# A change to a kernel

A Trainium2 kernel in raw Bass. Each change is traced through the code before it is run; then its result is given, and at the end why.

## The inputs

From the reference program:

~~~python
kernel_name = 'mk_macaron_d1_jaxref_r8_663ae5'
_drawn_inputs = setup_inputs
def setup_inputs(seed: int=0):
    np.random.seed(seed)
    _w = jnp.asarray
    def _L0_attn_setup():
        import jax, jax.numpy as jnp
        import numpy as np
        import math
        DIM_EMB = 128
        DIM_QK = 128
        DIM_V = 128
        NORM_FACT = 1.0 / math.sqrt(DIM_EMB)
        key = jax.random.key(seed)
        k0, k1, k2, k3 = jax.random.split(key, 4)
        x = jax.random.normal(k0, (4, 512, DIM_EMB), dtype=jnp.float32)
        s = 1.0 / math.sqrt(DIM_EMB)
        Wq = jax.random.uniform(k1, (DIM_QK, DIM_EMB), jnp.float32, -s, s)
        Wk = jax.random.uniform(k2, (DIM_QK, DIM_EMB), jnp.float32, -s, s)
        Wv = jax.random.uniform(k3, (DIM_V, DIM_EMB), jnp.float32, -s, s)
        return {'x': x, 'Wq': Wq, 'Wk': Wk, 'Wv': Wv}
    _L0_attn_in = _L0_attn_setup()
    def _L0_ffn_setup():
        import jax, jax.numpy as jnp
        import numpy as np
        TOP_K = 8
        key = jax.random.key(seed)
        ks = jax.random.split(key, 6)
        B, S, D, F, E = (2, 128, 128, 64, 64)
        x = jax.random.normal(ks[0], (B, S, D), dtype=jnp.float32)
        centroids = jax.random.normal(ks[1], (E, D), dtype=jnp.float32) * 0.05
        expert_biases = jnp.zeros((E,), dtype=jnp.float32)
        Ws_up = jax.random.normal(ks[2], (D, F), dtype=jnp.float32) / np.sqrt(D)
        Ws_down = jax.random.normal(ks[3], (F, D), dtype=jnp.float32) / np.sqrt(F)
        W_up = jax.random.normal(ks[4], (E, D, F), dtype=jnp.float32) / np.sqrt(D)
        W_down = jax.random.normal(ks[5], (E, F, D), dtype=jnp.float32) / np.sqrt(F)
        return {'x': x, 'centroids': centroids, 'expert_biases': expert_biases, 'Ws_up': Ws_up, 'Ws_down': Ws_down, 'W_up': W_up, 'W_down': W_down}
    _L0_ffn_in = _L0_ffn_setup()
    _d = {'L0_attn_x': _L0_attn_in['x'], 'L0_attn_Wq': _L0_attn_in['Wq'], 'L0_attn_Wk': _L0_attn_in['Wk'], 'L0_attn_Wv': _L0_attn_in['Wv'], 'L0_ffn_centroids': _L0_ffn_in['centroids'], 'L0_ffn_expert_biases': _L0_ffn_in['expert_biases'], 'L0_ffn_Ws_up': _L0_ffn_in['Ws_up'], 'L0_ffn_Ws_down': _L0_ffn_in['Ws_down'], 'L0_ffn_W_up': _L0_ffn_in['W_up'], 'L0_ffn_W_down': _L0_ffn_in['W_down']}
    _x0 = _d['L0_attn_x']
    _d['L0_attn_x'] = jax.random.normal(jax.random.fold_in(jax.random.key(seed), 1), (1, 2048, 128), dtype=_x0.dtype)
    del _x0
    return _d
def setup_inputs(seed=0):
    import zlib
    import numpy as np
    out = dict(_drawn_inputs(seed))
    spreads = {'L0_ffn_expert_biases': (0.0, 0.1)}
    factors = {}
    for name, (base, spread) in spreads.items():
        noise = np.random.default_rng([zlib.crc32(name.encode()), seed]).standard_normal(out[name].shape)
        drawn = base * np.exp(spread * noise) if base else spread * noise
        out[name] = jnp.asarray(drawn.astype(out[name].dtype))
    for name, factor in factors.items():
        out[name] = (out[name] * factor).astype(out[name].dtype)
    return out
~~~

## The kernel

This version passes the check below. Parts that the changes do not touch are left out, as marked.

~~~python
from contextlib import ExitStack
import concourse.bass as bass
from concourse import mybir
F32 = mybir.dt.float32
F32R = mybir.dt.float32r
ALU = mybir.AluOpType
ACT = mybir.ActivationFunctionType
AX = mybir.AxisListType.X
P = 128
CH = 512
TPC = CH // P
EPS = 1e-5
TOP = 8
LAG = 3
# ... lines 15 to 21 stand in the diff
    T, D = x_d.shape
    E = cent_d.shape[1]
    F = wsup_d.shape[1]
    assert D == P and 2 * F == P and 2 * E == P and T % CH == 0
    NT = T // P
    NCH = T // CH
    PAIRS = E // 2
    UNITS = PAIRS + 1
    NQ = NT // GT
    GW = GT * P
    KB = T // CH
    NORM = 1.0 / float(D) ** 0.5
    NR = 4
    WP = 8
    PW = E * F // WP
    SP = 4
    x_v = x_d.rearrange("(t p) d -> p t d", p=P)
    out_v = out_d.rearrange("(t p) d -> p t d", p=P)
    with ExitStack() as ctx:
        def sb(name, shape, dt=F32, stack=ctx):
            return stack.enter_context(nc.sbuf_tensor(name, shape, dt))
        def sem(name):
            return ctx.enter_context(nc.semaphore(name))
        x = sb("x", [P, NT, D])
        ident = sb("ident", [P, P])
        spread = sb("spread", [P, E], F32R)
        wup = [sb("wup_hi", [P, E * F], F32R), sb("wup_lo", [P, E * F], F32R)]
        wdn = [sb("wdn_hi", [P, PAIRS, D], F32R), sb("wdn_lo", [P, PAIRS, D], F32R)]
        early = ctx.enter_context(ExitStack())
        xnT_b = [sb("xnT_hi_b", [P, 2, CH], F32R, early)]
        xn_b, cwT_b1 = sb("xn_b", [P, TPC, D], F32, early), sb("cwT_b1", [P, CH], F32R, early)
        xnT_b.append(sb("xnT_lo_b", [P, 2, CH], F32R, early))
        biased_b, aff_b = sb("biased_b", [P, TPC, E], F32, early), sb("aff_b", [P, TPC, E], F32, early)
# ... lines 55 to 57 left out
        v = [sb("v_hi", [P, NT, D], F32R), sb("v_lo", [P, NT, D], F32R)]
        SM = E + F + 3 * D
        small = [sb("small_hi", [P, SM], F32R), sb("small_lo", [P, SM], F32R)]
        wsdn = [sb("wsdn_hi", [F, D], F32R), sb("wsdn_lo", [F, D], F32R)]
        bias = sb("bias", [P, E])
        mhalf = sb("mhalf", [P, TPC])
        cen = [s[:, 0:E] for s in small]
        wsup = [s[:, E:E + F] for s in small]
        wq, wk, wv = ([s[:, E + F + i * D:E + F + (i + 1) * D] for s in small] for i in range(3))
        cwT_0 = sb("cwT_0", [P, CH], F32R)
        stat = sb("stat", [P, 2, TPC, 6])
        mv = sb("mv", [P, 2, TPC, 2])
        rs = sb("rs", [P, 2, 4, TPC])
        rec = sb("rec", [P, TPC, E])
        sil = sb("sil", [P, TPC, E])
        rest = sb("rest", [P, TPC, E])
        top = sb("top", [P, TPC, TOP])
        wsum = sb("wsum", [P, 2, TPC])
        cw2 = sb("cw2", [P, TPC, 2 * E])
        ffn = ctx.enter_context(ExitStack())
        xnT_a = [sb("xnT_hi_a", [P, 2, CH], F32R, ffn), sb("xnT_lo_a", [P, 2, CH], F32R, ffn)]
        xn_a, cwT_a1 = sb("xn_a", [P, TPC, D], F32, ffn), sb("cwT_a1", [P, CH], F32R, ffn)
        biased_a, aff_a = sb("biased_a", [P, TPC, E], F32, ffn), sb("aff_a", [P, TPC, E], F32, ffn)
        silu = sb("silu", [P, NS, CH], F32, ffn)
        sel = sb("sel", [P, E, F], F32R, ffn)
        gated = sb("gated", [P, NG, CH], F32, ffn)
        with ExitStack() as first:
            raws = sb("raws", [P, SM], F32, first)
            rawd = sb("rawd", [F, D], F32, first)
        gpart = [sb("gpart_hi", [P, NGP, CH], F32R, ffn), sb("gpart_lo", [P, NGP, CH], F32R, ffn)]
        with ExitStack() as first:
            raw = sb("raw", [P, NR, PW], F32, first)
        x2T = [sb("x2T_hi", [P, CH], F32R, ffn), sb("x2T_lo", [P, CH], F32R, ffn)]
        yT = sb("yT", [P, CH], F32, ffn)
        xn2 = sb("xn2", [P, TPC, D], F32, ffn)
        ffn.close()
        xnT, xn, cwT = [xnT_a, xnT_b], [xn_a, xn_b], [[cwT_0, cwT_a1], [cwT_0, cwT_b1]]
        biased, aff = [biased_a, biased_b], [aff_a, aff_b]
        pT = [sb("pT_hi", [P, 2, NT, GW], F32R), sb("pT_lo", [P, 2, NT, GW], F32R)]
# ... lines 97 to 99 left out
        psums = sb("psums", [P, NT, KB])
        pinv = sb("pinv", [P, 2, GT, 2])
        oT = sb("oT", [P, GW])
        bank = [ctx.enter_context(nc.psum_tensor(f"bank{i}", [P, CH], F32)) for i in range(4)]
        lrow = ctx.enter_context(nc.psum_tensor("lrow", [P, 4 * CH], F32))
        hid = [lrow[:, 0:CH], lrow[:, CH:2 * CH]]
        gate = [lrow[:, 2 * CH:3 * CH], lrow[:, 3 * CH:4 * CH]]
        yacc = [bank[0], bank[1]]
        mp, mq = bank[2], bank[3]
        tb, ob = [bank[2], bank[3]], [bank[0], bank[1]]
        s_x = [sem(f"x_in{c}") for c in range(NCH)]
        s_small, s_bias = sem("small_in"), sem("bias_in")
        s_raw = [sem(f"raw_in{i}") for i in range(NR)]
        s_out = sem("out_stored")
        s_pool = sem("pool_step")
        s_id, s_spread = sem("ident_made"), sem("spread_made")
        s_wh, s_wl = sem("small_hi_made"), sem("small_lo_made")
        s_whi = sem("weight_piece_hi")
        s_w = sem("weight_piece_split")
        s_sel = sem("sel_piece_made")
        s_hid, s_gate = sem("hidden_ready"), sem("gate_ready")
        s_silu, s_gated = sem("silu_done"), sem("gated_done")
        s_ghi, s_glo, s_glop = sem("gated_hi_done"), sem("gated_lo_done_dve"), sem("gated_lo_done_pool")
# ... lines 123 to 137 stand in the diff
        def wait_low(eng, U):
            pool = on_pool(U % UNITS)
            eng.wait_ge(s_glop if pool else s_glo, lows(U, pool))
        def flat(t):
            return t[:, :, :].rearrange("p t d -> p (t d)")
        def low_part(eng, U):
            m = P if U % UNITS else F
            eng.wait_ge(s_ghi, U + 1)
            return eng.tensor_tensor(gpart[1][0:m, U % NGP, :], gated[0:m, U % NG, :],
                                     gpart[0][0:m, U % NGP, :].bitcast(F32), ALU.subtract)
# ... lines 148 to 152 left out
        def _(sp):
            for c in range(NCH):
                sp.dma_start(x[:, c * TPC:(c + 1) * TPC, :], x_v[:, c * TPC:(c + 1) * TPC, :]).then_inc(s_x[c], 16)
                if c == 0:
                    for src, lo, n in ((cent_d, 0, E), (wsup_d, E, F), (wq_d, E + F, D),
                                       (wk_d, E + F + D, D), (wv_d, E + F + 2 * D, D)):
                        sp.dma_start(raws[:, lo:lo + n], src).then_inc(s_small, 16)
                    sp.dma_start(rawd[:, :], wsdn_d).then_inc(s_small, 16)
                    sp.dma_start(bias[:, :], bias_d.partition_broadcast(P)).then_inc(s_bias, 16)
# ... lines 162 to 166 left out
            for c in range(NCH):
                sp.wait_ge(e_x, NCH + c + 1)
                sp.dma_start(out_v[:, c * TPC:(c + 1) * TPC, :], x[:, c * TPC:(c + 1) * TPC, :]).then_inc(s_out, 16)
            sp.wait_ge(s_out, 16 * NCH)
        @block.gpsimd
        def _(pool):
            steps = [0]
            def link(ins):
                steps[0] += 1
                ins.then_inc(s_pool, 1)
                pool.wait_ge(s_pool, steps[0])
            def rstd(k, n, stats, done):
                pool.wait_ge(stats, n + 1)
                ve, y, t, r = (rs[:, k, i, :] for i in range(4))
                link(nc.gpsimd.tensor_scalar(ve, mv[:, k, :, 1], EPS, None, ALU.add))
                link(nc.gpsimd.tensor_tensor(y, ve, mhalf[:, :], ALU.pow))
                link(nc.gpsimd.tensor_tensor(t, y, y, ALU.mult))
                link(nc.gpsimd.tensor_tensor(t, t, ve, ALU.mult))
                link(nc.gpsimd.tensor_scalar(t, t, -0.5, 1.5, ALU.mult, ALU.add))
                nc.gpsimd.tensor_tensor(r, y, t, ALU.mult).then_inc(done, 1)
            def piece_lo(k):
                pool.wait_ge(s_whi, k + 1)
                nc.gpsimd.tensor_tensor(piece(k, 1), raw[:, k % NR, :], piece(k, 0).bitcast(F32), ALU.subtract).then_inc(s_w, 1)
            def weights(n):
                pool.wait_ge(p_sil, n + 1)
                pool.wait_ge(p_top, n + 1)
                link(nc.gpsimd.tensor_tensor(rec[:, :, :], rec[:, :, :], sil[:, :, :], ALU.mult))
                nc.gpsimd.tensor_tensor(rec[:, :, :], rec[:, :, :], rest[:, :, :], ALU.mult).then_inc(p_w, 1)
            def normed_weights(n):
                pool.wait_ge(p_inv, n + 1)
                inv = wsum[:, 1, :].unsqueeze(2).to_broadcast([P, TPC, E])
                link(nc.gpsimd.tensor_tensor(cw2[:, :, 0:E].bitcast(F32R), rec[:, :, :], inv, ALU.mult))
                link(nc.gpsimd.tensor_tensor(rec[:, :, :], rec[:, :, :], inv, ALU.mult))
                nc.gpsimd.tensor_tensor(cw2[:, :, E:2 * E], rec[:, :, :], cw2[:, :, 0:E], ALU.subtract).then_inc(p_cw, 1)
            link(nc.gpsimd.memset(ident[:, :], 0.0))
            nc.gpsimd.affine_select(out=ident[:, :], in_=ident[:, :], compare_op=ALU.not_equal, fill=1.0,
                                    base=0, pattern=[[-1, P]], channel_multiplier=1).then_inc(s_id, 1)
            link(nc.gpsimd.memset(mhalf[:, :], -0.5))
            for f in range(2):
                for c in range(NCH):
                    n = f * NCH + c
                    if c == 0:
                        rstd(0, n, p_st, p_rs)
                        if f == 0:
                            for k in range(NR):
                                piece_lo(k)
                        weights(n)
                        normed_weights(n)
                    for u in range(UNITS):
                        if on_pool(u):
                            low_part(nc.gpsimd, n * UNITS + u).then_inc(s_glop, 1)
# ... lines 218 to 230 stand in the diff
        @block.scalar
        def _(act):
            def silu_unit(u, n):
                U = n * UNITS + u
                m = P if u else F
                act.wait_ge(s_hid, U + 1)
                if U >= NS:
                    act.wait_ge(s_gated, U - NS + 1)
                nc.scalar.activation(silu[0:m, U % NS, :], hid[U % 2][0:m, :], ACT.Silu).then_inc(s_silu, 1)
            def hi_unit(u, n):
                U = n * UNITS + u
                m = P if u else F
# ... lines 243 to 245 left out
                nc.scalar.copy(gpart[0][0:m, U % NGP, :], gated[0:m, U % NG, :]).then_inc(s_ghi, 1)
            def pro_hi(n):
                act.wait_ge(p_xT, n + 1)
                nc.scalar.copy(xnT[n // NCH][0][:, n % 2, :], mp[:, :]).then_inc(p_hi, 1)
            def pro_sil(n):
                act.wait_ge(p_affs, n + 1)
                nc.scalar.activation(sil[:, :, :], aff[n // NCH][:, :, :], ACT.Silu).then_inc(p_sil, 1)
            def pro_cwT(n):
                act.wait_ge(p_cwT, n + 1)
                nc.scalar.copy(cwT[n // NCH][n % 2][:, :], mp[:, :]).then_inc(p_cwr, 1)
            def epi_y(n):
                act.wait_ge(s_down, (n + 1) * UNITS)
                if n:
                    act.wait_ge(e_yT, n)
                nc.scalar.mul(yT[:, :], yacc[n % 2][:, :], 0.5).then_inc(e_y, 1)
            def epi_hi(c):
                act.wait_ge(e_xT, c + 1)
                nc.scalar.copy(x2T[0][:, :], mq[:, :]).then_inc(e_hi, 1)
            def epi_proj_hi(c, k):
# ... lines 265 to 284 stand in the diff
                for c in range(NCH):
                    n = f * NCH + c
                    if c == 0:
# ... lines 288 to 297 stand in the diff
                            piece_hi(NR + u // 2)
# ... lines 299 to 317 stand in the diff
                        if f == 0:
                            epi_hi(c)
                            for k in range(3):
                                epi_proj_hi(c, k)
                if f == 0:
                    def exp_bank(t, j):
                        if j == 0:
                            act.wait_ge(a_mx, t + 1)
                        if t:
                            act.wait_ge(a_t, KB * (t - 1) + j + 1)
                        nc.scalar.activation(prow[:, j * CH:(j + 1) * CH], lrow[:, j * CH:(j + 1) * CH], ACT.Exp,
                                             bias=nmax[:, t % 2:t % 2 + 1], accum_out=psums[:, t, j:j + 1]).then_inc(a_exp, 1)
                    def turn_hi(t, q):
# ... lines 331 to 333 left out
                        nc.scalar.copy(pT[0][:, t // GT % 2, 4 * q:4 * q + 4, t % GT * P:(t % GT + 1) * P],
                                       tb[q % 2][:, :].rearrange("p (k n) -> p k n", n=P)).then_inc(a_thi, 1)
                    def o_copy(g):
# ... lines 337 to 339 left out
                        nc.scalar.copy(oT[:, :], ob[g % 2][:, 0:GW]).then_inc(a_oc, 1)
                    for t in range(NT):
                        if t == T_XT:
                            pro_hi(NCH)
                        exp_bank(t, 0)
                        exp_bank(t, 1)
                        turn_hi(t, 0)
                        exp_bank(t, 2)
                        turn_hi(t, 1)
                        exp_bank(t, 3)
                        turn_hi(t, 2)
# ... lines 351 to 358 stand in the diff
            def link(ins):
                steps[0] += 1
                ins.then_inc(s_dve, 1)
                dve.wait_ge(s_dve, steps[0])
            def gate_unit(u, n):
                U = n * UNITS + u
                dve.wait_ge(s_silu, U + 1)
                if U >= NG:
                    dve.wait_ge(s_ghi, U - NG + 1)
                    wait_low(dve, U - NG)
                if u == 0:
                    nc.vector.tensor_copy(gated[0:F, U % NG, :], silu[0:F, U % NS, :]).then_inc(s_gated, 1)
                    return
                R = n * PAIRS + u - 1
                dve.wait_ge(s_gate, R + 1)
                nc.vector.tensor_tensor(gated[:, U % NG, :], silu[:, U % NS, :], gate[R % 2], ALU.mult).then_inc(s_gated, 1)
# ... lines 375 to 419 stand in the diff
                link(nc.vector.tensor_scalar(wsum[:, 0, :], wsum[:, 0, :], 1e-8, None, ALU.add))
                nc.vector.reciprocal(wsum[:, 1, :], wsum[:, 0, :]).then_inc(p_inv, 1)
            def epi_x(n, c):
                dve.wait_ge(e_yT, n + 1)
                nc.vector.tensor_tensor(x[:, c * TPC:(c + 1) * TPC, :], x[:, c * TPC:(c + 1) * TPC, :],
                                        mq[:, :].rearrange("p (t d) -> p t d", d=D), ALU.add).then_inc(e_x, 1)
            def epi_lo(c):
                dve.wait_ge(e_hi, c + 1)
                nc.vector.tensor_tensor(x2T[1][:, :], mq[:, :], x2T[0][:, :].bitcast(F32), ALU.subtract).then_inc(e_lo, 1)
            def epi_proj_lo(c, k):
# ... lines 430 to 436 stand in the diff
            dve.wait_ge(s_x[0], 16)
            stats(0, 0, p_st)
            dve.wait_ge(s_id, 1)
            nc.vector.tensor_tensor(spread[:, :], ident[:, 0:E], ident[:, E:2 * E], ALU.add).then_inc(s_spread, 1)
            dve.wait_ge(s_wh, 2)
            nc.vector.tensor_tensor(small[1][:, :], raws[:, :], small[0][:, :].bitcast(F32), ALU.subtract).then_inc(s_wl, 1)
            nc.vector.tensor_tensor(wsdn[1][:, :], rawd[:, :], wsdn[0][:, :].bitcast(F32), ALU.subtract).then_inc(s_wl, 1)
            dve.wait_ge(s_bias, 16)
            for f in range(2):
                for c in range(NCH):
                    n = f * NCH + c
                    if c == 0:
# ... lines 449 to 475 stand in the diff
                                epi_x(n - 1, c - 1)
# ... lines 477 to 488 stand in the diff
                        if f == 0:
                            epi_stats(c)
                            normed(1, c, c, xn2, e_rs, e_xn)
                            epi_lo(c)
                            for k in range(3):
                                epi_proj_lo(c, k)
                if f == 0:
                    def turn_lo(t, q):
                        dve.wait_ge(a_thi, 4 * t + q + 1)
                        at = (slice(None), t // GT % 2, slice(4 * q, 4 * q + 4), slice(t % GT * P, (t % GT + 1) * P))
                        nc.vector.tensor_tensor(pT[1][at], tb[q % 2][:, :].rearrange("p (k n) -> p k n", n=P),
                                                pT[0][at].bitcast(F32), ALU.subtract).then_inc(a_tlo, 1)
                    def max_bank(t, j):
                        dve.wait_ge(a_l, KB * t + j + 1)
                        return nc.vector.reduce_max(pmax[:, j:j + 1], lrow[:, j * CH:(j + 1) * CH], AX)
# ... lines 504 to 507 left out
                    def inverse(g):
                        link(nc.vector.tensor_reduce(pinv[:, g % 2, :, 0], psums[:, GT * g:GT * (g + 1), :], AX, ALU.add))
                        link(nc.vector.reciprocal(pinv[:, g % 2, :, 1], pinv[:, g % 2, :, 0]))
                        link(nc.vector.tensor_scalar(pinv[:, g % 2, :, 0], pinv[:, g % 2, :, 1], NORM, None, ALU.mult))
                    def add_o(g):
                        dve.wait_ge(a_oT, g + 1)
                        inverse(g)
                        for i in range(GT):
                            ins = nc.vector.scalar_tensor_tensor(
                                out=x[:, GT * g + i, :], in0=ob[g % 2][:, GW + i * P:GW + (i + 1) * P],
                                scalar=pinv[:, g % 2, i, 0:1], in1=x[:, GT * g + i, :], op0=ALU.mult, op1=ALU.add)
                        ins.then_inc(a_x, 1)
                    for t in range(NT):
                        if t == T_XT:
                            normed(0, NCH, 0, xn[1], p_rs, p_xn)
                        for j in range(KB):
                            if t:
                                turn_lo(t - 1, j)
                            ins = max_bank(t, j)
                        link(ins)
                        row_max(t)
                        if t % GT == 1 and t // GT >= 2:
                            add_o(t // GT - 2)
                        if t == T_XT - 1:
                            stats(0, 0, p_st)
# ... lines 533 to 542 stand in the diff
        @block.tensor
        def _(pe):
            def product(out, a, b):
                nc.tensor.matmul(out, a[0], b[1], start=True, stop=False)
                nc.tensor.matmul(out, a[1], b[0], start=False, stop=False)
                return nc.tensor.matmul(out, a[0], b[0], start=False, stop=True)
            def up(u, n):
                U = n * UNITS + u
                if n == 0 and u and (u - 1) % (PAIRS // WP) == 0:
# ... lines 552 to 555 left out
                product(hid[U % 2][0:P if u else F, :], w, [a[:, n % 2, :] for a in xnT[n // NCH]]).then_inc(s_hid, 1)
                if u:
# ... lines 558 to 560 left out
                    if n % NCH == 0 and (u - 1) % (PAIRS // SP) == 0:
                        pe.wait_ge(s_sel, n // NCH * SP + (u - 1) // (PAIRS // SP) + 1)
                    one = sel[:, 2 * u - 2:2 * u, :].rearrange("p e f -> p (e f)")
                    nc.tensor.matmul(gate[R % 2], one, cwT[n // NCH][n % 2][:, :], start=True, stop=True).then_inc(s_gate, 1)
            def down(u, n):
                U = n * UNITS + u
                m = P if u else F
# ... lines 568 to 578 left out
            def turn(src, ps, done):
                for i in range(TPC):
                    ins = nc.tensor.transpose(ps[:, i * P:(i + 1) * P], src[:, i * P:(i + 1) * P], ident[:, :])
                ins.then_inc(done, 1)
            def pro_xT(n):
                pe.wait_ge(p_xn, n + 1)
                if n:
                    pe.wait_ge(p_cwr, n)
                turn(flat(xn[n // NCH]), mp, p_xT)
            def pro_aff(n):
                pe.wait_ge(p_lo, n + 1)
                for i in range(TPC):
                    ins = product(mp[:, i * E:(i + 1) * E], [a[:, n % 2, i * P:(i + 1) * P] for a in xnT[n // NCH]], cen)
                ins.then_inc(p_aff, 1)
            def pro_cw(n):
                pe.wait_ge(p_cw, n + 1)
                turn(flat(cw2), mp, p_cwT)
            def epi_yT(n):
                pe.wait_ge(e_y, n + 1)
                if 0 < n <= NCH:
                    pe.wait_ge(e_prlo, 3 * n)
                elif n:
                    pe.wait_ge(e_x, n)
                turn(yT, mq, e_yT)
            def epi_xT(c):
                pe.wait_ge(e_xn, c + 1)
                turn(flat(xn2), mq, e_xT)
# ... lines 606 to 618 stand in the diff
                for c in range(NCH):
                    n = f * NCH + c
                    if n == 0:
# ... lines 622 to 628 stand in the diff
                        up(u, n)
                        if u >= LAG:
                            down(u - LAG, n)
# ... lines 632 to 651 stand in the diff
                        epi_yT(n)
                        if f == 0:
                            epi_xT(c)
                            for k in range(3):
                                epi_proj(c, k)
                if f == 0:
                    def logits(t, j):
                        if t:
                            pe.wait_ge(a_exp, KB * (t - 1) + j + 1)
                        product(lrow[:, j * CH:(j + 1) * CH], [a[:, t * P:(t + 1) * P] for a in qT],
                                [a[:, j * CH:(j + 1) * CH] for a in kT]).then_inc(a_l, 1)
                    def turn_p(t, q):
                        pe.wait_ge(a_exp, KB * t + q + 1)
                        if 4 * t + q >= 2:
                            pe.wait_ge(a_tlo, 4 * t + q - 1)
                        if q == 0 and t == T_XT:
                            pe.wait_ge(p_lo, NCH + 1)
                        if q == 0 and t == T_AFF:
                            pe.wait_ge(p_affs, NCH + 1)
                        turn(prow[:, q * CH:(q + 1) * CH], tb[q % 2], a_t)
                    def weigh(g, ks):
                        for k in ks:
                            if k == 0 and g >= 2:
                                pe.wait_ge(a_x, g - 1)
                            if k % 4 == 0:
                                pe.wait_ge(a_tlo, 4 * (GT * g + GT - 1) + k // 4 + 1)
                            p = [a[:, g % 2, k, :] for a in pT]
                            o = ob[g % 2][:, 0:GW]
                            nc.tensor.matmul(o, v[0][:, k, :], p[1], start=(k == 0), stop=False)
                            nc.tensor.matmul(o, v[1][:, k, :], p[0], start=False, stop=False)
                            ins = nc.tensor.matmul(o, v[0][:, k, :], p[0], start=False, stop=(k == NT - 1))
                            if k == NT - 1:
                                ins.then_inc(a_o, 1)
                    def turn_o(g):
                        pe.wait_ge(a_oc, g + 1)
                        for i in range(GT):
                            ins = nc.tensor.transpose(ob[g % 2][:, GW + i * P:GW + (i + 1) * P],
                                                      oT[:, i * P:(i + 1) * P], ident[:, :])
                        ins.then_inc(a_oT, 1)
                    pe.wait_ge(e_prlo, 3 * NCH)
                    half = NT // GT
                    for t in range(NT):
                        g = t // GT
                        at = t % GT * half
                        for j, n_k in enumerate(SHARE):
# ... lines 697 to 699 left out
                            if j == KB - 1:
                                if t % GT == 1 and g >= 2:
                                    turn_o(g - 2)
                                if t == T_XT:
                                    pe.wait_ge(a_tlo, 4 * (t - 1) + 3)
                                    pro_xT(NCH)
                                if t == T_AFF:
                                    pe.wait_ge(a_tlo, 4 * (t - 1) + 3)
                                    pro_aff(NCH)
                            if g:
                                weigh(g - 1, range(at, at + n_k))
# ... lines 711 to 720 stand in the diff
    import concourse.bacc as bacc
    from concourse.bass_utils import run_bass_kernel_spmd as run
    x = np.asarray(L0_attn_x)
    b, s, d = x.shape
    w_up, w_down = np.asarray(L0_ffn_W_up), np.asarray(L0_ffn_W_down)
    e, _, f = w_up.shape
    arrays = {
        "x": x.reshape(b * s, d),
        "w_up": w_up.transpose(1, 0, 2).reshape(d, e * f),
# ... lines 730 to 734 left out
        "wq": np.asarray(L0_attn_Wq).T,
        "wk": np.asarray(L0_attn_Wk).T,
        "wv": np.asarray(L0_attn_Wv).T,
# ... lines 738 to 745 left out
~~~

## The check

Each version is built for the chip and then run in the instruction-level simulator with its race detector on. The run must end, and the outputs must be finite and agree with the reference within bounds. A version can fail by a data race, a semaphore race, a deadlock, NaN or inf, wrong values, a read of memory that it has not written, or a refusal by the build. The simulator fills memory that was never written with NaN and refuses most reads of bytes that still belong to an earlier tile.

## Change 1, to the kernel above

~~~diff
--- before.py
+++ after.py
@@ -15,7 +15,7 @@
 NS, NG, NGP = 3, 3, 4
 GT = 2
 T_XT, T_AFF = 13, 14
-SHARE = (0, 1, 2, 5)
+SHARE = (0, 1, 1, 6)
 LOWEST = -3.4e38
 TINY = 1e-15
 def macaron_kernel(nc, x_d, wup_d, wdn_d, wsup_d, wsdn_d, cent_d, bias_d, wq_d, wk_d, wv_d, out_d):
@@ -123,15 +123,17 @@
         s_down = sem("down_done")
         s_dve = sem("dve_step")
         p_st, p_rs, p_xn, p_xT, p_hi, p_lo = (sem("p_" + n) for n in ("stats", "rstd", "xn", "xT", "hi", "lo"))
-        p_aff, p_affs, p_sil, p_top, p_w, p_inv, p_cw, p_cwT, p_cwr = (
-            sem("p_" + n) for n in ("aff", "aff_read", "sil", "top", "w", "inv", "cw", "cwT", "cwT_read"))
+        p_aff, p_affs, p_bias, p_max, p_sil, p_top, p_w, p_inv, p_cw, p_cwT, p_cwr = (
+            sem("p_" + n) for n in ("aff", "aff_read", "biased", "max", "sil", "top", "w", "inv", "cw", "cwT", "cwT_read"))
         e_y, e_yT, e_x, e_st, e_rs, e_xn, e_xT, e_hi, e_lo = (
             sem("e_" + n) for n in ("y", "yT", "x", "stats", "rstd", "xn", "xT", "hi", "lo"))
         e_pr, e_prhi, e_prlo = sem("e_proj"), sem("e_proj_hi"), sem("e_proj_lo")
         a_l, a_mx, a_exp, a_t, a_thi, a_tlo = (sem("a_" + n) for n in ("logits", "max", "exp", "pT", "pT_hi", "pT_lo"))
         a_o, a_oc, a_oT, a_x = (sem("a_" + n) for n in ("o", "o_copied", "oT", "x"))
+        def proj_bank(c, k):
+            return lrow[:, k * CH:(k + 1) * CH] if c == NCH - 1 else mq[:, :]
         def on_pool(u):
-            return u % 3 == 2
+            return u % 2 == 1
         def lows(U, pool):
             units = [u for u in range(UNITS) if on_pool(u) == pool]
             return U // UNITS * len(units) + sum(u <= U % UNITS for u in units)
@@ -218,13 +220,13 @@
                         if n == 0 and u % 2 == 0 and NR + u // 2 < 2 * WP:
                             piece_lo(NR + u // 2)
                         if c + 1 < NCH:
-                            if u == 3:
+                            if u == 4:
                                 rstd(0, n + 1, p_st, p_rs)
-                            if u == 20:
+                            if u == 22:
                                 weights(n + 1)
-                            if u == 23:
+                            if u == 25:
                                 normed_weights(n + 1)
-                        if f == 0 and c and u == 12:
+                        if f == 0 and c and u == 14:
                             rstd(1, c - 1, e_st, e_rs)
                 if f == 0:
                     rstd(1, NCH - 1, e_st, e_rs)
@@ -265,20 +267,20 @@
                 act.wait_ge(e_pr, 3 * c + k + 1)
                 dst = (qT[0][:, c * CH:(c + 1) * CH], kT[0][:, c * CH:(c + 1) * CH],
                        v[0][:, c * TPC:(c + 1) * TPC, :].rearrange("p t d -> p (t d)"))[k]
-                nc.scalar.copy(dst, mq[:, :]).then_inc(e_prhi, 1)
+                nc.scalar.copy(dst, proj_bank(c, k)).then_inc(e_prhi, 1)
             def piece_hi(k):
                 act.wait_ge(s_raw[k % NR], 16 * (k // NR + 1))
                 nc.scalar.copy(piece(k, 0), raw[:, k % NR, :]).then_inc(s_whi, 1)
-            def make_sel():
-                for k in range(SP):
-                    at = slice(k * E // SP, (k + 1) * E // SP)
-                    nc.scalar.copy(sel[:, at, :], spread[:, at].bitcast(F32).unsqueeze(2)
-                                   .to_broadcast([P, E // SP, F])).then_inc(s_sel, 1)
+            def make_sel(k):
+                at = slice(k * E // SP, (k + 1) * E // SP)
+                nc.scalar.copy(sel[:, at, :], spread[:, at].bitcast(F32).unsqueeze(2)
+                               .to_broadcast([P, E // SP, F])).then_inc(s_sel, 1)
             act.wait_ge(s_small, 16 * 6)
             nc.scalar.copy(small[0][:, :], raws[:, :]).then_inc(s_wh, 1)
             nc.scalar.copy(wsdn[0][:, :], rawd[:, :]).then_inc(s_wh, 1)
             act.wait_ge(s_spread, 1)
-            make_sel()
+            for k in range(SP):
+                make_sel(k)
             for k in range(NR):
                 piece_hi(k)
             for f in range(2):
@@ -288,10 +290,7 @@
                         if f == 0:
                             pro_hi(n)
                             pro_sil(n)
-                        else:
-                            pro_sil(n)
-                            make_sel()
-                        pro_cwT(n)
+                            pro_cwT(n)
                     for u in range(UNITS):
                         silu_unit(u, n)
                         if n == 0 and u % 2 == 0 and NR + u // 2 < 2 * WP:
@@ -299,19 +298,19 @@
                         if u or c:
                             hi_unit(*((u - 1, n) if u else (UNITS - 1, n - 1)))
                         if c + 1 < NCH:
-                            if u == 8:
+                            if u == 12:
                                 pro_hi(n + 1)
-                            if u == 13:
+                            if u == 18:
                                 pro_sil(n + 1)
-                            if u == 27:
+                            if u == 31:
                                 pro_cwT(n + 1)
                         if c:
                             if u == 5:
                                 epi_y(n - 1)
-                            if f == 0 and u == 18:
+                            if f == 0 and u == 19:
                                 epi_hi(c - 1)
-                            if f == 0 and u in (21, 24, 28):
-                                epi_proj_hi(c - 1, (21, 24, 28).index(u))
+                            if f == 0 and u in (23, 26, 29):
+                                epi_proj_hi(c - 1, (23, 26, 29).index(u))
                     if c == NCH - 1:
                         hi_unit(UNITS - 1, n)
                         epi_y(n)
@@ -351,8 +350,13 @@
                         turn_hi(t, 3)
                         if t % GT == 0 and t // GT >= 2:
                             o_copy(t // GT - 2)
+                    pro_sil(NCH)
                     o_copy(NQ - 2)
+                    make_sel(0)
+                    pro_cwT(NCH)
                     o_copy(NQ - 1)
+                    for k in range(1, SP):
+                        make_sel(k)
         @block.vector
         def _(dve):
             steps = [0]
@@ -375,45 +379,54 @@
             def lo_unit(u, n):
                 if not on_pool(u):
                     low_part(nc.vector, n * UNITS + u).then_inc(s_glo, 1)
-            def stats(k, c, done):
-                for i in range(TPC):
+            def raw_stats(k, c, tiles):
+                for i in tiles:
                     ins = nc.vector.bn_stats(stat[:, k, i, :], x[:, c * TPC + i, :])
-                link(ins)
+                return ins
+            def stats(k, c, done, tiles=range(TPC)):
+                link(raw_stats(k, c, tiles))
                 for i in range(TPC):
                     ins = nc.vector.bn_aggr(mv[:, k, i, :], stat[:, k, i, :])
                 ins.then_inc(done, 1)
-            def normed(k, n, c, dst, ready, done):
+            def normed(k, n, c, dst, ready, done, tiles=range(TPC)):
                 dve.wait_ge(ready, n + 1)
-                for i in range(TPC):
+                for i in tiles:
                     ins = nc.vector.tensor_scalar(dst[:, i, :], x[:, c * TPC + i, :], mv[:, k, i, 0:1],
                                                   rs[:, k, 3, i:i + 1], ALU.subtract, ALU.mult)
-                ins.then_inc(done, 1)
+                if TPC - 1 in tiles:
+                    ins.then_inc(done, 1)
             def pro_lo(n):
                 dve.wait_ge(p_hi, n + 1)
                 hi, lo = (a[:, n % 2, :] for a in xnT[n // NCH])
                 nc.vector.tensor_tensor(lo, mp[:, :], hi.bitcast(F32), ALU.subtract).then_inc(p_lo, 1)
             def bc(ap):
                 return ap.unsqueeze(1).to_broadcast([P, TPC, E])
-            def pro_aff(n):
-                dve.wait_ge(p_aff, n + 1)
+            def pro_aff(n, step):
+                f = n // NCH
                 ps = mp[:, 0:TPC * E].rearrange("p (t e) -> p t e", e=E)
-                f = n // NCH
-                nc.vector.tensor_tensor(biased[f][:, :, :], ps, bc(bias[:, :]), ALU.add)
-                link(nc.vector.tensor_copy(rest[:, :, :], ps))
-                link(nc.vector.tensor_tensor(rec[:, :, :], rest[:, :, :], ps, ALU.mult))
-                link(nc.vector.tensor_scalar(rec[:, :, :], rec[:, :, :], TINY * TINY, 2 * TINY, ALU.is_lt, ALU.mult))
-                nc.vector.tensor_tensor(aff[f][:, :, :], rec[:, :, :], ps, ALU.add).then_inc(p_affs, 1)
-            def pro_top(n):
+                if step == 0:
+                    dve.wait_ge(p_aff, n + 1)
+                    link(nc.vector.tensor_copy(rest[:, :, :], ps))
+                    link(nc.vector.tensor_tensor(rec[:, :, :], rest[:, :, :], ps, ALU.mult))
+                else:
+                    link(nc.vector.tensor_scalar(rec[:, :, :], rec[:, :, :], TINY * TINY, 2 * TINY, ALU.is_lt, ALU.mult))
+                    nc.vector.tensor_tensor(aff[f][:, :, :], rec[:, :, :], ps, ALU.add).then_inc(p_affs, 1)
+                    nc.vector.tensor_tensor(biased[f][:, :, :], ps, bc(bias[:, :]), ALU.add).then_inc(p_bias, 1)
+            def pro_top(n, step):
                 b = biased[n // NCH]
-                for i in range(TPC):
-                    ins = nc.vector.max(top[:, i, :], b[:, i, :])
-                link(ins)
-                for i in range(TPC):
-                    ins = nc.vector.match_replace(rest[:, i, :], top[:, i, :], b[:, i, :], LOWEST)
-                link(ins)
-                dve.wait_ge(p_affs, n + 1)
-                nc.vector.reciprocal(rec[:, :, :], aff[n // NCH][:, :, :])
-                nc.vector.tensor_tensor(rest[:, :, :], rest[:, :, :], b[:, :, :], ALU.not_equal).then_inc(p_top, 1)
+                if step == 0:
+                    dve.wait_ge(p_bias, n + 1)
+                    for i in range(TPC):
+                        ins = nc.vector.max(top[:, i, :], b[:, i, :])
+                    ins.then_inc(p_max, 1)
+                if step == 1:
+                    dve.wait_ge(p_max, n + 1)
+                    for i in range(TPC):
+                        ins = nc.vector.match_replace(rest[:, i, :], top[:, i, :], b[:, i, :], LOWEST)
+                    link(ins)
+                    nc.vector.tensor_tensor(rest[:, :, :], rest[:, :, :], b[:, :, :], ALU.not_equal)
+                if step == 2:
+                    nc.vector.reciprocal(rec[:, :, :], aff[n // NCH][:, :, :]).then_inc(p_top, 1)
             def pro_sum(n):
                 dve.wait_ge(p_w, n + 1)
                 link(nc.vector.tensor_reduce(wsum[:, 0, :], rec[:, :, :], AX, ALU.add))
@@ -430,7 +443,7 @@
                 dve.wait_ge(e_prhi, 3 * c + k + 1)
                 dst = [(qT[h][:, c * CH:(c + 1) * CH], kT[h][:, c * CH:(c + 1) * CH],
                         v[h][:, c * TPC:(c + 1) * TPC, :].rearrange("p t d -> p (t d)"))[k] for h in range(2)]
-                nc.vector.tensor_tensor(dst[1], mq[:, :], dst[0].bitcast(F32), ALU.subtract).then_inc(e_prlo, 1)
+                nc.vector.tensor_tensor(dst[1], proj_bank(c, k), dst[0].bitcast(F32), ALU.subtract).then_inc(e_prlo, 1)
             def epi_stats(c):
                 dve.wait_ge(e_x, c + 1)
                 stats(1, c, e_st)
@@ -449,27 +462,39 @@
                         if f == 0:
                             normed(0, n, 0, xn[f], p_rs, p_xn)
                             pro_lo(n)
-                            pro_aff(n)
-                            pro_top(n)
-                        pro_sum(n)
+                            pro_aff(n, 0)
+                            pro_aff(n, 1)
+                            for step in range(3):
+                                pro_top(n, step)
+                            pro_sum(n)
                     for u in range(UNITS):
                         gate_unit(u, n)
                         if u or c:
                             lo_unit(*((u - 1, n) if u else (UNITS - 1, n - 1)))
                         if c + 1 < NCH:
-                            if u == 1:
+                            if u == 0:
                                 if f == 0:
                                     dve.wait_ge(s_x[c + 1], 16)
-                                stats(0, c + 1, p_st)
-                            if u == 5:
-                                normed(0, n + 1, c + 1, xn[f], p_rs, p_xn)
+                                raw_stats(0, c + 1, (0, 1))
+                            if u == 2:
+                                stats(0, c + 1, p_st, (2, 3))
+                            if u == 6:
+                                normed(0, n + 1, c + 1, xn[f], p_rs, p_xn, (0, 1))
                             if u == 8:
+                                normed(0, n + 1, c + 1, xn[f], p_rs, p_xn, (2, 3))
+                            if u == 12:
                                 pro_lo(n + 1)
-                            if u == 12:
-                                pro_aff(n + 1)
                             if u == 15:
-                                pro_top(n + 1)
+                                pro_aff(n + 1, 0)
+                            if u == 16:
+                                pro_aff(n + 1, 1)
+                            if u == 18:
+                                pro_top(n + 1, 0)
+                            if u == 20:
+                                pro_top(n + 1, 1)
                             if u == 22:
+                                pro_top(n + 1, 2)
+                            if u == 24:
                                 pro_sum(n + 1)
                         if c:
                             if u == 9:
@@ -477,12 +502,14 @@
                             if f == 0:
                                 if u == 10:
                                     epi_stats(c - 1)
-                                if u == 14:
-                                    normed(1, c - 1, c - 1, xn2, e_rs, e_xn)
-                                if u == 18:
+                                if u == 16:
+                                    normed(1, c - 1, c - 1, xn2, e_rs, e_xn, (0, 1))
+                                if u == 17:
+                                    normed(1, c - 1, c - 1, xn2, e_rs, e_xn, (2, 3))
+                                if u == 19:
                                     epi_lo(c - 1)
-                                if u in (21, 24, 28):
-                                    epi_proj_lo(c - 1, (21, 24, 28).index(u))
+                                if u in (23, 26, 29):
+                                    epi_proj_lo(c - 1, (23, 26, 29).index(u))
                     if c == NCH - 1:
                         lo_unit(UNITS - 1, n)
                         epi_x(n, c)
@@ -533,10 +560,14 @@
                         if t == T_XT:
                             pro_lo(NCH)
                         if t == T_AFF:
-                            pro_aff(NCH)
-                    pro_top(NCH)
+                            pro_aff(NCH, 0)
+                            pro_aff(NCH, 1)
+                            pro_top(NCH, 0)
+                    pro_top(NCH, 1)
+                    pro_top(NCH, 2)
                     for j in range(KB):
                         turn_lo(NT - 1, j)
+                    pro_sum(NCH)
                     add_o(NQ - 2)
                     add_o(NQ - 1)
                     dve.wait_ge(a_x, NQ)
@@ -606,13 +637,14 @@
             def epi_proj(c, k):
                 if k == 0:
                     pe.wait_ge(e_lo, c + 1)
-                else:
+                elif c < NCH - 1:
                     pe.wait_ge(e_prlo, 3 * c + k)
+                out = proj_bank(c, k)
                 if k < 2:
-                    ins = product(mq[:, :], (wq, wk)[k], [a[:, :] for a in x2T])
+                    ins = product(out, (wq, wk)[k], [a[:, :] for a in x2T])
                 else:
                     for i in range(TPC):
-                        ins = product(mq[:, i * D:(i + 1) * D], [a[:, i * P:(i + 1) * P] for a in x2T], wv)
+                        ins = product(out[:, i * D:(i + 1) * D], [a[:, i * P:(i + 1) * P] for a in x2T], wv)
                 ins.then_inc(e_pr, 1)
             pe.wait_ge(s_id, 1)
             for f in range(2):
@@ -622,7 +654,6 @@
                         pro_xT(n)
                         pe.wait_ge(s_wl, 2)
                         pro_aff(n)
-                    if c == 0:
                         pro_cw(n)
                     pe.wait_ge(p_cwr, n + 1)
                     for u in range(UNITS):
@@ -632,20 +663,20 @@
                         elif c:
                             down(UNITS - LAG + u, n - 1)
                         if c + 1 < NCH:
-                            if u == 7:
+                            if u == 11:
                                 pro_xT(n + 1)
-                            if u == 11:
+                            if u == 14:
                                 pro_aff(n + 1)
-                            if u == 26:
+                            if u == 30:
                                 pro_cw(n + 1)
                         if c:
                             if u == 8:
                                 epi_yT(n - 1)
                             if f == 0:
-                                if u == 17:
+                                if u == 18:
                                     epi_xT(c - 1)
-                                if u in (20, 23, 27):
-                                    epi_proj(c - 1, (20, 23, 27).index(u))
+                                if u in (22, 25, 28):
+                                    epi_proj(c - 1, (22, 25, 28).index(u))
                     if c == NCH - 1:
                         for u in range(UNITS - LAG, UNITS):
                             down(u, n)
@@ -711,10 +742,10 @@
                                 at += n_k
                     for j in range(KB):
                         turn_p(NT - 1, j)
+                    weigh(NQ - 1, range(NT))
                     turn_o(NQ - 2)
-                    weigh(NQ - 1, range(NT))
+                    pro_cw(NCH)
                     turn_o(NQ - 1)
-                    pe.wait_ge(a_tlo, 4 * NT)
 def kernel(L0_attn_x, L0_attn_Wq, L0_attn_Wk, L0_attn_Wv, L0_ffn_centroids, L0_ffn_expert_biases,
            L0_ffn_Ws_up, L0_ffn_Ws_down, L0_ffn_W_up, L0_ffn_W_down):
     import numpy as np
~~~

### Trace

1. Hunks in order.
- `SHARE` becomes (0, 1, 1, 6).
- New semaphores `p_bias` and `p_max`; `proj_bank` sends the last chunk's projections to `lrow` banks 0 to 2; `on_pool` takes odd units.
- Pool: later unit numbers for `rstd`, `weights`, `normed_weights`.
- ACT: `make_sel(k)` one piece per call; f=1 `pro_sil`, `make_sel`, `pro_cwT` move to the attention tail; unit numbers move.
- DVE: `stats`, `normed`, `pro_aff`, `pro_top` split; in `pro_aff` the `biased` add moves behind the `p_affs` increment; `pro_sum(NCH)` moves to the tail.
- PE: `epi_proj` drops a wait for the last chunk; `pro_cw(NCH)` moves; the tail is reordered and `pe.wait_ge(a_tlo, 4 * NT)` is removed.

2. `SHARE`: NT=16, GT=2, half=8, and 0+1+1+6=8. For t=2g, j=1 runs k=0, j=2 runs k=1, j=3 runs k=2..7. The k=4 part waits for `a_tlo` 4(t-1)+2, which DVE posts through `turn_lo(t - 1, 1)`. For t=2g+1, k runs 8..15. All k are covered once, with `start` at 0 and `stop` at 15.

3. `on_pool`: UNITS=33 gives 16 odd units and 17 even ones. `lows` counts by list, and `wait_low` uses the same predicate as both producers. Unit 32 and unit 0 both fall to DVE; for U=33 the DVE count is 17+1=18, which agrees.

4. Do the split prologue steps deadlock? DVE `normed` ends at u=8, PE `pro_xT` is at 11, ACT `pro_hi` and DVE `pro_lo` at 12, PE `pro_aff` at 14, DVE at 15 and 16, ACT `pro_sil` at 18, DVE `pro_top` at 18, 20, 22. Pool `weights` is at 22, DVE `pro_sum` at 24, Pool `normed_weights` at 25, PE `pro_cw` at 30, ACT at 31. Each producer stands no later in unit order than its consumer. Pool blocked at 22 has already issued low unit 21, and DVE gate 24 needs exactly unit 21. No cycle here.

5. `proj_bank`, c=3: PE writes `lrow` banks 0, 1, 2 (`hid[0]`, `hid[1]`, `gate[0]`). The last x2T chain runs through `epi_yT`, which waits for `e_y`, and that follows `s_down` at (n+1)*33; the downs consume gated units, whose SiLU and multiply have already read those banks. The dropped wait protected `mq`; now k=0, 1, 2 use three different banks. `logits(0, j)` comes after `pe.wait_ge(e_prlo, 3 * NCH)`. Bank `mq` was last read by `epi_lo`, and `e_lo` is waited for at k=0. Closed.

6. `pro_top`: step 2 reads `aff` without its former `p_affs` wait. Step 0 waits for `p_bias`, which the `biased` add posts after `aff` on the same strict FIFO; the add follows the `aff` write in that queue. `p_max` guards `top`, and `link` guards `rest`. These reads close.

7. `pro_aff` reads PSUM through `ps = mp[:, 0:TPC * E]`, and mp is bank2, which is also `tb[0]`. Who may overwrite bank2 after it? In the FFN chunks the next writer is `pro_cw`, behind `p_cw`, which hangs on `p_top` and thus on `p_bias`. In attention the next writer is different: `turn_p(14, 0)` writes `tb[0]`.

8. That writer's waits are `a_exp` at 4*14+1=57, `a_tlo` at 4*14+0-1=55, and, because T_AFF is 14, `pe.wait_ge(p_affs, NCH + 1)`, value 5. Which DVE reads of bank2 does value 5 cover? The increment hangs on `nc.vector.tensor_tensor(aff[f]..., rec, ps, ALU.add).then_inc(p_affs, 1)`. Behind it now stands `nc.vector.tensor_tensor(biased[f]..., ps, bc(bias[:, :]), ALU.add).then_inc(p_bias, 1)`, which reads the same bank. Formerly that add was issued first and FIFO put it before the increment.

9. Does another wait cover it? `a_tlo` 55 is `turn_lo(13, 2)`, done at DVE t=14, j=2, before `pro_aff(NCH, ...)`. `a_exp` 57 follows `row_max(14)`, also issued before `pro_aff(NCH, ...)`. The only printed wait on `p_bias` is DVE's own. DVE's `turn_lo(14, 0)` needs `a_thi`, which needs `turn_p(14, 0)`, so DVE work of t=15 cannot be its guard. Lines 697 to 699 are left out, but the explicit `p_affs` wait inside `turn_p` is the guard of this bank. Once it reaches 5, PE may transpose into bank2 while DVE's `biased` add is reading it. The Trainium skill's PSUM page says that a TensorE write and a VectorE read in one bank and quadrant raise a collision, with no arbitration by the hardware. This is an unordered access.

10. Tail of PE: the removed `a_tlo` 64 wait is replaced by `weigh(NQ - 1)`, whose k=12 waits for 4*15+4=64, before `pro_cw` writes mp. That part is ordered. `o_copy(7)` can get `a_oT` from `turn_o(6)`. `pro_sum(NCH)` stands after the last `turn_lo`; Pool's `weights(NCH)` gets `p_sil` from ACT after the last `turn_hi`. No cycle shows.

11. Does the early `make_sel(0)` alias anything live? The `ffn` stack is closed before `pT` is allocated, so both begin at one base. Before `sel`: 4096+4096 (xnT_a), 2048 (xn_a), 2048 (cwT_a1), 1024, 1024, 6144 (silu), total 20480. Piece 0 of `sel` covers 20480 to 24575. `pT_hi` is 2*16*256*4=32768 bytes; slot 1 begins at 16384, with 1024 bytes per k, so the piece covers slot 1, k=4..7.

12. Slot 1 belongs to g=7, since 7%2=1. `weigh(NQ - 1, range(NT))` reads those k, and DVE's `turn_lo(15, 1)` reads them too. On ACT, `make_sel(0)` follows `o_copy(NQ - 2)`, whose data come from `weigh(6)`; the printed part of `make_sel` has no wait. The waits inside `o_copy` are left out, so that half cannot be shown fully, yet the copy of group 6 has no need of group 7. Formerly `make_sel` came after `o_copy(NQ - 1)`, whose input is `weigh(7)`'s result. This is a second likely unordered overwrite.

13. Weighing: the bank2 race of steps 8 and 9 comes first, at t=14 to 15, and rests on printed increments and waits. The `sel` overwrite follows in the tail and is of the same kind; it could also spoil values, but the race detector should report earlier. The forecast is a data race, first between the `biased` add and `turn_p(14, 0)`.

Verdict before the run: it fails with a data race (chance of passing: 4 in 100).

### Result

The version failed with a data race.

~~~text
PsumBankConflict: PSUM bank conflict (core 0): PE WRITE(bank2) and the earlier DVE READ(bank2) both use PSUM bank 2, partitions 0-31, and nothing orders them: the earlier instruction is DVE instruction #569 and engine PE is only synchronized with DVE instructions through #568.
Prior Instruction I-4076 : DVE TensorTensor out=[dt.float32@biased_b_set:[[256, 128], [1, 256]]] in=[dt.float32@bank2_set:[[512, 128], [1, 256]], dt.float32@bias_set:[[64, 128], [0, 4], [1, 64]]] op=AluOpType.add  update:S[p_biased]++1
Current Instruction I-7598 :  PE Matmult wait:S[p_aff_read]>=5 out=[dt.float32@bank2_set:[[512, 128], [1, 128]]] in=[dt.float32@ident_set:[[128, 128], [1, 128]], dt.float32@prow_set:[[2048, 128], [1, 128]]] start_tensor_calc=True stop_tensor_calc=True is_transpose=True tile_size=(128, 128) tile_position=(0, 0) 
~~~

## Trying a fix

Steps 8 and 9 found this: DVE #569 is the `biased` add (update `p_bias`), #568 carries `p_affs`, and PE's transpose waits only for `p_affs` 5. `turn_p` must wait for `p_bias`. Step 12's likely twin needs `weigh(7)` finished, so `make_sel(0)` gets `a_o` at `NQ`.

~~~diff
--- before.py
+++ after.py
@@ -353,4 +353,5 @@
                     pro_sil(NCH)
                     o_copy(NQ - 2)
+                    act.wait_ge(a_o, NQ)
                     make_sel(0)
                     pro_cwT(NCH)
@@ -699,5 +700,5 @@
                             pe.wait_ge(p_lo, NCH + 1)
                         if q == 0 and t == T_AFF:
-                            pe.wait_ge(p_affs, NCH + 1)
+                            pe.wait_ge(p_bias, NCH + 1)
                         turn(prow[:, q * CH:(q + 1) * CH], tb[q % 2], a_t)
                     def weigh(g, ks):
~~~

`p_bias` 5 comes from the last bank2 read of `pro_aff(NCH, 1)`, which needs nothing of `turn_p(14, 0)`. `a_o` 8 ends `weigh(7)`; that needs `a_x` 6 and `a_tlo` 64, and neither needs `make_sel(0)`, so no cycle arises. No space is added. The remaining risk is a fault in the left-out waits or elsewhere in this large change that the first race hid; a pass is likely. Chance of passing: 86 in 100.

The patched version passed the check.

The run confirms that the patched version passes the check; it was not run on a chip. Waiting for `p_bias` cures the bank conflict. Issuing the `biased` add before the `aff` write again would be another place to mend it. No run tested the `a_o` wait alone, so its need is not proven; it rests partly on left-out waits of `o_copy`.

## Why change 1 failed

The rule follows from the Trainium skill's PSUM page: a TensorE write and a VectorE read of one bank and quadrant must be ordered. Before the change the `biased` add was issued ahead of the `aff` write, so the later `p_affs` increment covered all four of `pro_aff`'s reads of `mp`. On a chip. The harm is real if the two accesses overlap: that page has such a pair raising `PSUM_COLLISION` without arbitration, with wrong data for the reader.

The trace in hindsight. Steps 8 and 9 decided it, and they hold.

Step 10 guesses at the waits of `o_copy`, and step 12 partly rests on them. In step 12 the read by `turn_lo(15, 1)` is likely ordered: `turn_p(15, 3)` waits for `a_tlo` 62, and the wait in `turn_hi` is left out. `weigh(7)` remains the likely partner.

The message does not settle that second fault, since the run stopped at the first. The patched version closes both at once, so its pass does not settle it either.

To carry over. When an access to a PSUM bank or another shared buffer is moved behind the instruction whose semaphore releases it, look up every wait on that semaphore, in other phases and under other names of the memory too, and check that this wait, or another one, still covers the last access.
